# A change to a kernel

A Trainium2 kernel in raw Bass. Each change is traced through the code before it is run; then its result is given, and at the end why.

## The inputs

From the reference program:

~~~python
kernel_name = 'mk_xattn_ffn_d1_seqx_r4_8e2e26'
~~~

The reference program's inputs, by name, type and shape:

~~~text
x: float32 [4, 512, 256]
ctx_768: float32 [4, 512, 192]
L0_xattn_Wq: float32 [256, 256]
L0_xattn_bq: float32 [256]
L0_xattn_Wk: float32 [192, 256]
L0_xattn_bk: float32 [256]
L0_xattn_Wv: float32 [192, 256]
L0_xattn_bv: float32 [256]
L0_ffn_Wr: float32 [8, 256]
L0_ffn_W1: float32 [8, 1024, 256]
L0_ffn_b1: float32 [8, 1024]
L0_ffn_W2: float32 [8, 256, 1024]
L0_ffn_b2: float32 [8, 256]
~~~

## The kernel

This version passes the check below. Parts that the changes do not touch are left out, as marked.

~~~python
import math
from contextlib import ExitStack
import concourse.bass as bass
from concourse import mybir
F32 = mybir.dt.float32
F16 = mybir.dt.float16
BF16 = mybir.dt.bfloat16
I32 = mybir.dt.int32
ALU = mybir.AluOpType
ACT = mybir.ActivationFunctionType
AX = mybir.AxisListType
P = 128
B, LQ, D = 4, 512, 256
LK, TXT = 512, 192
E, M = 8, 1024
EPS = 1e-5
LEAST = -3e38
SCALE = float(D) ** -0.5
QT = LQ // P
KT = LK // P
NT = B * QT
DC = D // P
MC = M // P
TXT2 = TXT - P
N = NT * P
META = 4
ROW = D + META
TR = 2 * P
REGION = TR + N
UNITS = 2 * E
RING = 3
QUARTERS = 4
MQ = MC // QUARTERS
EARLY = -(-(2 * (B - 1) * LQ - E * (TR - 1)) // TR)
BLOCKS = (2 * N - EARLY * TR + E * (P - 1)) // P
SINGLES = E - 1
PAIRS = (BLOCKS - SINGLES) // 2
LATE = PAIRS + SINGLES
SLOTS = EARLY + LATE
SEG = 2 * E
XB = 2
MB = 4
def expert_tiles():
    pairs = [(s,) for s in range(EARLY + PAIRS)]
    singles = list(range(EARLY + PAIRS, SLOTS))
    return pairs + [tuple(singles[k:k + 2]) for k in range(0, SINGLES, 2)]
TILES = expert_tiles()
NTILES = len(TILES)
def is_pair(t):
    return TILES[t][0] < EARLY + PAIRS
def halves(t):
    return 2 if is_pair(t) else len(TILES[t])
BEFORE = [sum(halves(k) for k in range(t)) for t in range(NTILES + 1)]
def projection_order():
    def steps(name, b, count):
        return [(name, b, k) for k in range(count)]
    order = steps("k", 0, DC) + steps("v", 0, KT) + steps("xt", 0, DC) + steps("q", 0, DC)
    for b in range(B):
        u = QT * b
        if b:
            order += steps("sum", u - 1, 1) + steps("x2t", b - 1, DC) + steps("logits", b - 1, 1)
        order += steps("sum", u, 1)
        if b + 1 < B:
            order += steps("k", b + 1, DC) + steps("sum", u + 1, 1) + steps("xt", b + 1, DC)
            order += steps("v", b + 1, KT) + steps("sum", u + 2, 1) + steps("q", b + 1, DC)
        if b:
            order += steps("rank", b - 1, 1)
    order += steps("sum", UNITS - 3, 1) + steps("sum", UNITS - 2, 1) + steps("sum", UNITS - 1, 1)
    order += steps("x2t", B - 1, DC) + steps("logits", B - 1, 1) + steps("rank", B - 1, 1)
    return {use: n for n, use in enumerate(order)}
def taken_by_vector(use, n):
    return use[0] == "rank" or (use[0] in ("v", "q") and n % 2 == 1)
def build(nc, x, ctxT, Wq, bq, Wk, bk, Wv, bv, WrT, W1T, b1, W2T, b2, rows, out):
    uses = projection_order()
    with ExitStack() as ctx:
        def psum(name, shape, dt=F32):
            return ctx.enter_context(nc.psum_tensor(name, shape, dt))
        def sem(name):
            return ctx.enter_context(nc.semaphore(name))
        def sb(name, shape, dt=F32, scope=ctx):
            return scope.enter_context(nc.sbuf_tensor(name, shape, dt))
        w1h = sb("w1h", [P, E, DC * M], F16)
        w1l = sb("w1l", [P, E, DC * M], F16)
        w2h = sb("w2h", [P, E, MC * D], F16)
        w2l = sb("w2l", [P, E, MC * D], F16)
        ident = sb("ident", [P, P])
        before = sb("before", [P, P], BF16)
# ... lines 88 to 93 left out
        lane = sb("lane", [P, 2])
        spare = sb("spare", [P, 2], I32)
        b1_sb = sb("b1_sb", [P, E, MC])
# ... lines 97 to 108 left out
        up = sb("up", [P, UNITS, 2], I32)
        down = sb("down", [P, UNITS, 2], I32)
# ... lines 111 to 114 left out
        expert_of = sb("expert_of", [P, SLOTS], I32)
        row_of = sb("row_of", [P, SLOTS], I32)
        rank_of = sb("rank_of", [P, SLOTS])
        again = sb("again", [P, SLOTS])
        have, whole, units, pairs = (sb(name, [P, E], I32) for name in ("have", "whole", "units", "pairs"))
# ... lines 120 to 149 left out
        xm = sb("xm", [P, MB, 2, META])
        gates = sb("gates", [P, 4, 2])
        attn = ExitStack()
        def sa(name, shape, dt=F32):
            return sb(name, shape, dt, attn)
# ... lines 155 to 178 left out
        gh = sm("gh", [P, 2, MC, TR], F16)
        gl = sm("gl", [P, 2, MC, TR], F16)
        xT = sm("xT", [P, XB, 2 * DC, TR], F16)
# ... lines 182 to 189 left out
        h_ps = [s_ps[0], s_ps[1], t_ps[0], t_ps[1]]
        y_ps = o_ps
# ... lines 192 to 235 left out
        tables_ready = sem("tables_ready")
# ... lines 237 to 239 left out
        xt_in = [sem(f"xt_in{i}") for i in range(XB)]
        meta_in = [sem(f"meta_in{i}") for i in range(MB)]
        h_full = sem("h_full")
        g_ready = sem("g_ready")
        gs_ready = sem("gs_ready")
        y_full = sem("y_full")
        y_ready = sem("y_ready")
        g_high = sem("g_high")
        y_biased = sem("y_biased")
        gated = sem("gated")
# ... lines 250 to 252 left out
        def unit_tiles(u):
            e = u // 2
            return (w1h[:, e, :], w1l[:, e, :]) if u % 2 == 0 else (w2h[:, e, :], w2l[:, e, :])
        def rows_in(t):
            return 16 * sum(len(TILES[k]) for k in range(t % XB, t + 1, XB))
        def metas_in(t):
            return 16 * sum(len(TILES[k]) for k in range(t % MB, t + 1, MB))
        block = ctx.enter_context(nc.Block())
        @block.sync
        def _(sp):
            def load_unit(u):
                if u >= RING:
                    sp.wait_ge(low_ready, u - RING + 1)
                src = W1T[u // 2] if u % 2 == 0 else W2T[u // 2]
                c = DC if u % 2 == 0 else MC
                sp.dma_start(staged[:, u % RING, :].rearrange("p (c n) -> p c n", c=c),
                             src.rearrange("(c p) n -> p c n", p=P)).then_inc(staged_in[u % RING], 16)
            def load_ctx(b):
                if b:
                    sp.wait_ge(proj_full, uses["v", b - 1, KT - 1] + 1)
                sp.dma_start(ctx_sb[:, 0, :], ctxT[b, 0:P, :]).then_inc(ctx_in, 16)
                sp.dma_start(ctx_sb[0:TXT2, 1, :], ctxT[b, P:TXT, :]).then_inc(ctx_in, 16)
            sp.dma_start(wk_sb[:, 0, :], Wk[0:P, :]).then_inc(wk_in, 16)
            sp.dma_start(wk_sb[0:TXT2, 1, :], Wk[P:TXT, :]).then_inc(wk_in, 16)
            load_ctx(0)
            sp.dma_start(x_sb[:, 0, :, :], x[0].rearrange("(t p) d -> p t d", p=P)).then_inc(x_in[0], 16)
            sp.dma_start(wv_sb[:, 0, :], Wv[0:P, :]).then_inc(w_in, 16)
            sp.dma_start(wv_sb[0:TXT2, 1, :], Wv[P:TXT, :]).then_inc(w_in, 16)
            sp.dma_start(wq_sb[:], Wq.rearrange("(c p) n -> p c n", p=P)).then_inc(w_in, 16)
            sp.dma_start(x_sb[:, 1, :, :], x[1].rearrange("(t p) d -> p t d", p=P)).then_inc(x_in[1], 16)
            sp.dma_start(wr_sb[:], WrT.rearrange("(c p) n -> p c n", p=P)).then_inc(wr_in, 16)
            for u in range(RING):
                load_unit(u)
            load_ctx(1)
            for u in range(RING, UNITS):
                if u % QT == 1 and u // QT + 1 < B:
                    load_ctx(u // QT + 1)
                load_unit(u)
            def load_rows(t):
                if t >= XB:
                    sp.wait_ge(h_full, QUARTERS * (t - XB + 1))
                if t >= MB:
                    sp.wait_ge(added, 16 * BEFORE[t - MB + 1])
                wide = TR if is_pair(t) else P
                for r, slot in enumerate(TILES[t]):
                    first = sp.value_load(row_of[0:1, slot:slot + 1], min_val=0, max_val=E * REGION - wide)
                    sp.dma_start_transpose(xT[:, t % XB, :, r * P:r * P + wide],
                                           rows[bass.ds(first, wide), 0:D].bitcast(F16)).then_inc(xt_in[t % XB], 16)
                    sp.dma_start(xm[:, t % MB, r:r + wide // P, :],
                                 rows[bass.ds(first, wide), D:ROW].rearrange("(h p) d -> p h d", p=P)).then_inc(meta_in[t % MB], 16)
            sp.wait_ge(tables_ready, 1)
            sp.wait_ge(pads_set, 16 * E)
            sp.wait_ge(sent[0], 16 * QT * 4)
            sp.wait_ge(sent[1], 16 * QT * 2)
            load_rows(0)
            load_rows(1)
            sp.wait_ge(low_ready, UNITS)
            sp.dma_start(b2_sb[:], b2.partition_broadcast(P)).then_inc(b2_in, 16)
            for t in range(2, EARLY):
                load_rows(t)
            sp.wait_ge(tables_ready, 2)
            for i in range(2):
                sp.wait_ge(sent[i], 16 * QT * 4)
            for t in range(EARLY, NTILES):
                load_rows(t)
            sp.wait_ge(spare_set, 16)
            sp.wait_ge(stored, 16 * B)
            sp.wait_ge(added, 16 * BEFORE[NTILES])
        @block.gpsimd
        def _(pool):
# ... lines 323 to 381 left out
            def second_over_first(b):
                pool.wait_ge(gap_ready, b + 1)
                nc.gpsimd.tensor_tensor(ratio[:], euler[:], gap[:], ALU.pow).then_inc(ratio_ready, 1)
            def send_rows(b, k):
                pool.wait_ge(gate_ready, b + 1)
                pool.wait_ge(row_split, 2 * (b + 1))
                for q in range(QT):
                    pool.indirect_dma_start(out=rows, out_offset=bass.IndirectOffsetOnAxis(ap=place[:, b, k, q:q + 1], axis=0),
                                            in_=send[b % 2][:, q, :], in_offset=None).then_inc(sent[b % 2], 16)
            rsqrt(0, 0, ln_var, ln_rstd)
            add_bv(0)
# ... lines 393 to 410 left out
            def scatter(t):
                for r in range(halves(t)):
                    pool.wait_ge(y_ready, BEFORE[t] + r + 1)
                    if r == 0 or not is_pair(t):
                        pool.wait_ge(added, 16 * (BEFORE[t] + r))
                    pool.indirect_dma_start(out=out, out_offset=bass.IndirectOffsetOnAxis(
                                                ap=xm[:, t % MB, r, META - 1:META].bitcast(I32), axis=0),
                                            in_=y2[:, t % 2, r, :], in_offset=None, compute_op=ALU.add).then_inc(added, 16)
            pool.wait_ge(stored, 16 * (B - 1))
            pool.wait_ge(spare_set, 16)
            scatter(0)
            second_over_first(B - 1)
            scatter(1)
            send_rows(B - 1, 0)
            send_rows(B - 1, 1)
            for t in range(2, EARLY):
                scatter(t)
            pool.wait_ge(stored, 16 * B)
            for t in range(EARLY, NTILES):
                scatter(t)
        @block.tensor
        def _(pe):
            pe.wait_ge(wk_in, 32)
            def begin(use):
                n = uses[use]
                if n >= 2:
                    pe.wait_ge(proj_free[n % 2], n // 2)
                return proj[n % 2]
            def taken(use):
                pe.wait_ge(proj_free[uses[use] % 2], uses[use] // 2 + 1)
            part = [P, TXT2]
            def keys(b):
                pe.wait_ge(ctx_in, 32 * (b + 1))
                for c in range(DC):
                    bank = begin(("k", b, c))
# ... lines 446 to 502 left out
            def turn_normal(b):
                pe.wait_ge(xn2_ready, b + 1)
                turn_rows("x2t", b, xn2)
            def logits(b):
                bank = begin(("logits", b, 0))
                taken(("x2t", b, 0))
                taken(("x2t", b, 1))
                for q in range(QT):
                    for c in range(DC):
                        i = nc.tensor.matmul(bank[:, q * E:(q + 1) * E], normT[:, c, q * P:(q + 1) * P],
                                             wr_sb[:, c, :], start=(c == 0), stop=(c == DC - 1))
                i.then_inc(proj_full, 1)
            def ranks(b):
                bank = begin(("rank", b, 0))
                pe.wait_ge(chosen_ready, b + 1)
                m = chosen[:].rearrange("p q e -> p (q e)")
                n = QT * E
                nc.tensor.matmul(bank[:, 0:n], before[:], m, start=True, stop=False, skip_group_check=True)
                for k in range(1, QT):
                    nc.tensor.matmul(bank[:, k * E:n], ones[:], m[:, 0:n - k * E], start=False, stop=False,
                                     skip_group_check=True)
                for k in range(QT):
                    i = nc.tensor.matmul(bank[:, n:n + E], ones[:], m[:, k * E:(k + 1) * E], start=False,
                                         stop=(k == QT - 1), skip_group_check=True)
                i.then_inc(proj_full, 1)
            def add_all(u):
                pe.wait_ge(squared, u + 1)
                bank = begin(("sum", u, 0))
                nc.tensor.matmul(bank[:, 0:2], ones32[:], sq[:, u, :], start=True, stop=True).then_inc(proj_full, 1)
# ... lines 532 to 573 left out
            add_all(UNITS - 3)
            add_all(UNITS - 2)
            add_all(UNITS - 1)
            def hidden(t, experts):
                pe.wait_ge(xt_in[t % XB], rows_in(t))
                wide = TR if is_pair(t) else P
                for m in range(MC):
                    if t and m % MQ == 0:
                        pe.wait_ge(g_ready, (t - 1) * QUARTERS + (m // MQ + 1))
                    for r, e in enumerate(experts):
                        k = 0
                        for w, x_at in ((w1h, 0), (w1h, DC), (w1l, 0)):
                            for c in range(DC):
                                at = c * M + m * P
                                to = (m % MQ) * TR + r * P
                                i = nc.tensor.matmul(h_ps[m // MQ][:, to:to + wide],
                                                     w[:, bass.ds(e, 1), at:at + P].rearrange("p a n -> p (a n)"),
                                                     xT[:, t % XB, x_at + c, r * P:r * P + wide],
                                                     start=(k == 0), stop=(k == 3 * DC - 1))
                                k += 1
                    if m % MQ == MQ - 1:
                        i.then_inc(h_full, 1)
            def second(t, experts):
                for chunks in (range(0, MC - MQ), range(MC - MQ, MC)):
                    for r in range(halves(t)):
                        e = experts[0] if is_pair(t) else experts[r]
                        if chunks[0] == 0 and t:
                            pe.wait_ge(y_ready, BEFORE[t - 1] + r + 1)
                        for m in chunks:
                            if r == 0 and m % MQ == 0:
                                pe.wait_ge(gs_ready, t * QUARTERS + (m // MQ + 1))
                            parts = ((gh, w2h), (gh, w2l), (gl, w2h))
                            for k, (l, w) in enumerate(parts):
                                i = nc.tensor.matmul(y_ps[r][:, 0:D], l[:, t % 2, m, r * P:(r + 1) * P],
                                                     w[:, bass.ds(e, 1), m * D:(m + 1) * D].rearrange("p a n -> p (a n)"),
                                                     start=(m == 0 and k == 0), stop=(m == MC - 1 and k == 2))
                        if chunks[-1] == MC - 1:
                            i.then_inc(y_full, 1)
            def experts_of(t):
                return [pe.value_load(expert_of[0:1, s:s + 1], min_val=0, max_val=E - 1) for s in TILES[t]]
            pe.wait_ge(tables_ready, 1)
            now = experts_of(0)
            pe.wait_ge(low_ready, UNITS)
            hidden(0, now)
            turn_normal(B - 1)
            logits(B - 1)
            for t in range(NTILES):
                then = None
                if t + 1 < NTILES:
                    if t + 1 == EARLY:
                        pe.wait_ge(tables_ready, 2)
                    then = experts_of(t + 1)
                    hidden(t + 1, then)
                if t == 0:
                    ranks(B - 1)
                second(t, now)
                now = then
        @block.scalar
        def _(act):
            act.dma_start(bk_sb[:], bk).then_inc(bk_in, 16)
            act.dma_start(bq_sb[:], bq).then_inc(b_in, 16)
            act.dma_start(b1_sb[:], b1).then_inc(b_in, 16)
            act.dma_start(bv_sb[:], bv.partition_broadcast(P)).then_inc(b_in, 16)
            act.wait_ge(bk_in, 16)
            def take(use, out_ap, in_ap, bias=None, scale=1.0):
                n = uses[use]
                if taken_by_vector(use, n):
                    return
                act.wait_ge(proj_full, n + 1)
                if bias is None:
                    nc.scalar.activation(out_ap, in_ap, ACT.Copy, scale=scale).then_inc(proj_free[n % 2], 1)
                else:
                    nc.scalar.activation(out_ap, in_ap, ACT.Identity, bias=bias, scale=scale).then_inc(proj_free[n % 2], 1)
            def soft(b, q):
                n = QT * b + q
                act.wait_ge(max_ready, n + 1)
                if n >= 2:
                    act.wait_ge(t_full, n - 1)
                nc.scalar.activation(probs[:, n % 2, :], s_ps[n % 2][:, 0:LK], ACT.Exp, bias=negmax[:, n:n + 1],
                                     accum_out=rowsum[:, n:n + 1]).then_inc(p_ready, 1)
# ... lines 654 to 739 left out
            high(UNITS - 1)
            nc.scalar.activation(warm[:, 1:2], warm[:, 0:1], ACT.Gelu).then_inc(warmed, 1)
            act.wait_ge(warmed, 1)
            act.wait_ge(tables_ready, 1)
            def gelus(t):
                experts = [act.value_load(expert_of[0:1, s:s + 1], min_val=0, max_val=E - 1) for s in TILES[t]]
                wide = TR if is_pair(t) else P
                for s in range(QUARTERS):
                    act.wait_ge(h_full, t * QUARTERS + (s + 1))
                    if t:
                        act.wait_ge(gs_ready, (t - 1) * QUARTERS + (s + 1))
                    for m in range(s * MQ, (s + 1) * MQ):
                        for r, e in enumerate(experts):
                            at = (m % MQ) * TR + r * P
                            i = nc.scalar.activation(g[:, m, r * P:r * P + wide], h_ps[s][:, at:at + wide], ACT.Gelu,
                                                     bias=b1_sb[:, bass.ds(e, 1), m:m + 1].rearrange("p a n -> p (a n)"),
                                                     scale=down[:, bass.ds(e * 2, 1), 0:1].rearrange("p a n -> p (a n)").bitcast(F32))
                    i.then_inc(g_ready, 1)
            for t in range(NTILES):
                if t == EARLY:
                    act.wait_ge(tables_ready, 2)
                gelus(t)
                if t == 0:
# ... lines 763 to 765 left out
        def _(dve):
            links = [0]
            def link(ins):
                links[0] += 1
                ins.then_inc(chain, 1)
                dve.wait_ge(chain, links[0])
            def set_out():
                dve.wait_ge(b_in, 48)
                dve.wait_ge(consts, 1)
                nc.vector.tensor_scalar(bqs_sb[:], bq_sb[:], SCALE, None, ALU.mult).then_inc(bqs_ready, 1)
                link(nc.vector.tensor_tensor(b1q[:], b1_sb[:], b1_sb[:], ALU.mult))
                link(nc.vector.tensor_scalar(b1q[:], b1q[:], 4.0, None, ALU.mult))
# ... lines 778 to 812 left out
            def ln2_apply(b):
                dve.wait_ge(ln2_rstd, b + 1)
                if b:
                    dve.wait_ge(proj_full, uses["x2t", b - 1, 1] + 1)
                    dve.wait_ge(row_split, 2 * b)
                for q in range(QT):
                    i = normal(1, b, q, xn2[:, q, :], x_sb[:, b % 2, q, :])
                i.then_inc(xn2_ready, 1)
# ... lines 821 to 857 left out
            def route_logits(b):
                n = uses["logits", b, 0]
                dve.wait_ge(proj_free[n % 2], n // 2 + 1)
                link(nc.vector.tensor_reduce(top[:], lg[:], AX.X, ALU.max))
                link(nc.vector.tensor_tensor(less_top[:], lg[:], wide(top[:]), ALU.subtract))
            def route_first(b):
                link(nc.vector.scalar_tensor_tensor(out=first_at[:], in0=less_top[:], scalar=0.0, in1=rank8[:],
                                                    op0=ALU.is_equal, op1=ALU.mult))
                link(nc.vector.tensor_reduce(first8[:], first_at[:], AX.X, ALU.max))
                link(nc.vector.tensor_tensor(first_one[:], rank8[:], wide(first8[:]), ALU.is_equal))
            def route_second(b):
                link(nc.vector.scalar_tensor_tensor(out=others[:], in0=first_one[:], scalar=LEAST,
                                                    in1=less_top[:], op0=ALU.mult, op1=ALU.add))
                nc.vector.tensor_reduce(gap[:], others[:], AX.X, ALU.max).then_inc(gap_ready, 1)
                dve.wait_ge(gap_ready, b + 1)
                link(nc.vector.tensor_tensor(second_at[:], others[:], wide(gap[:]), ALU.is_equal))
                link(nc.vector.tensor_tensor(second_at[:], second_at[:], rank8[:], ALU.mult))
                link(nc.vector.tensor_reduce(second8[:], second_at[:], AX.X, ALU.max))
                link(nc.vector.tensor_tensor(second_one[:], rank8[:], wide(second8[:]), ALU.is_equal))
                nc.vector.tensor_tensor(chosen[:], first_one[:], second_one[:], ALU.add).then_inc(chosen_ready, 1)
            def route_gates(b):
                if b >= 2:
                    dve.wait_ge(sent[b % 2], 32 * QT * (b // 2))
                if b == 0:
                    dve.wait_ge(pads_set, 16 * E)
                    dve.wait_ge(spare_set, 16)
                to = send[b % 2][:, :, D:ROW]
                nc.vector.tensor_copy(to[:, :, 2], first8[:])
                nc.vector.tensor_copy(to[:, :, 3].bitcast(I32), token[:, QT * b:QT * (b + 1)])
                dve.wait_ge(ratio_ready, b + 1)
                link(nc.vector.tensor_scalar(exp_sum[:], ratio[:], 1.0, None, ALU.add))
                link(nc.vector.reciprocal(exp_inv[:], exp_sum[:]))
                nc.vector.tensor_copy(to[:, :, 0], exp_inv[:])
                nc.vector.tensor_tensor(to[:, :, 1], ratio[:], exp_inv[:], ALU.mult)
            def route_places(b):
                n = uses["rank", b, 0]
                bank = proj[n % 2]
                dve.wait_ge(proj_full, n + 1)
                ahead = nextrow[:, b, :].unsqueeze(1).to_broadcast([P, QT, E])
                link(nc.vector.tensor_tensor(next_at[:], bank[:, 0:QT * E].rearrange("p (q e) -> p q e", e=E), ahead, ALU.add))
                nc.vector.tensor_tensor(nextrow[:, b + 1, :], bank[:, QT * E:QT * E + E], nextrow[:, b, :],
                                        ALU.add).then_inc(proj_free[n % 2], 1)
                nc.vector.tensor_tensor(place_of[:, 0], next_at[:], first_one[:], ALU.mult)
                link(nc.vector.tensor_tensor(place_of[:, 1], next_at[:], second_one[:], ALU.mult))
                link(nc.vector.tensor_reduce(place_sum[:], place_of[:], AX.X, ALU.add))
                nc.vector.tensor_copy(place[:, b, :, :], place_sum[:]).then_inc(gate_ready, 1)
# ... lines 904 to 994 left out
            def late_table():
                end = nextrow[:, B, :]
                link(nc.vector.scalar_tensor_tensor(out=have[:], in0=end, scalar=float(P - 1), in1=rest[:],
                                                    op0=ALU.add, op1=ALU.subtract))
                nc.vector.tensor_scalar(units[:], have[:], P.bit_length() - 1, None, ALU.logical_shift_right)
                link(nc.vector.tensor_scalar(pairs[:], have[:], P.bit_length(), None, ALU.logical_shift_right))
                nc.vector.tensor_copy(odd[:], units[:])
                link(nc.vector.tensor_scalar(lens[:, 0:E], pairs[:], 2.0, None, ALU.mult))
                nc.vector.tensor_reduce(pair_sum[:], lens[:, 0:E], AX.X, ALU.add)
                link(nc.vector.tensor_tensor(lens[:, E:SEG], odd[:], lens[:, 0:E], ALU.subtract))
                nc.vector.tensor_scalar(pair_sum[:], pair_sum[:], 0.5, None, ALU.mult)
                link(nc.vector.tensor_tensor_scan(last_seg[:], lens[:], none[:], 0.0, ALU.add, ALU.add))
                link(nc.vector.tensor_tensor(first_seg[:], last_seg[:], lens[:], ALU.subtract))
                link(nc.vector.scalar_tensor_tensor(out=late_pos[:], in0=slot_min[:], scalar=pair_sum[:], in1=slot_add[:],
                                                    op0=ALU.min, op1=ALU.add))
                link(nc.vector.tensor_tensor(late_hot[:], per_slot(late_pos[:], LATE, SEG), per_part(last_seg[:], LATE, SEG), ALU.is_ge))
                nc.vector.tensor_tensor(odd[:], lens[:, 0:E], first_seg[:, E:SEG], ALU.subtract)
                nc.vector.scalar_tensor_tensor(out=seg_row[:, 0:E], in0=first_seg[:, 0:E], scalar=-float(P), in1=rest[:],
                                               op0=ALU.mult, op1=ALU.add)
                link(nc.vector.tensor_reduce(late_seg[:], late_hot[:], AX.X, ALU.add))
                nc.vector.scalar_tensor_tensor(out=seg_row[:, E:SEG], in0=odd[:], scalar=float(P), in1=rest[:],
                                               op0=ALU.mult, op1=ALU.add)
                link(nc.vector.tensor_scalar(late_seg[:], late_seg[:], float(SEG - 1), None, ALU.min))
                nc.vector.tensor_copy(seg_end[:].rearrange("p (k e) -> p k e", k=2), per_part(end, 2, E))
                link(nc.vector.tensor_tensor(late_hot[:], per_slot(late_seg[:], LATE, SEG), per_part(seg_no[:], LATE, SEG), ALU.is_equal))
                nc.vector.tensor_tensor(late_row[:], late_hot[:], per_part(seg_row[:], LATE, SEG), ALU.mult)
                link(nc.vector.tensor_tensor(late_end[:], late_hot[:], per_part(seg_end[:], LATE, SEG), ALU.mult))
                nc.vector.tensor_reduce(late_at[:], late_row[:], AX.X, ALU.add)
                link(nc.vector.tensor_reduce(late_stop[:], late_end[:], AX.X, ALU.add))
                nc.vector.scalar_tensor_tensor(out=late_offset[:], in0=late_pos[:], scalar=float(P), in1=late_at[:],
                                               op0=ALU.mult, op1=ALU.add)
                link(nc.vector.tensor_tensor(late_stop[:], late_stop[:], slot_wide[:], ALU.subtract))
                nc.vector.tensor_scalar(late_back[:], late_seg[:], float(E), -float(E), ALU.is_ge, ALU.mult)
                link(nc.vector.tensor_tensor(late_start[:], late_offset[:], late_stop[:], ALU.min))
                link(nc.vector.tensor_tensor(late_expert[:], late_seg[:], late_back[:], ALU.add))
                nc.vector.tensor_copy(expert_of[:, EARLY:SLOTS], late_expert[:])
                nc.vector.tensor_scalar(rank_of[:, EARLY:SLOTS], late_expert[:], -1.0, float(E), ALU.mult, ALU.add)
                nc.vector.tensor_tensor(again[:, EARLY:SLOTS], late_offset[:], late_start[:], ALU.subtract)
                nc.vector.tensor_copy(row_of[:, EARLY:SLOTS], late_start[:]).then_inc(tables_ready, 1)
            aggregate(1, B - 1, stats2_ready, ln2_var)
            early_table()
# ... lines 1036 to 1042 left out
            for u in range(0, UNITS, 2):
                nc.vector.tensor_tensor(undo[:, u // 2:u // 2 + 1], down[:, u, 1:2].bitcast(F32),
                                        down[:, u + 1, 0:1].bitcast(F32), ALU.mult)
            dve.wait_ge(tables_ready, 1)
            def split(t, s, experts):
                dve.wait_ge(g_ready, t * QUARTERS + (s + 1))
                m = slice(s * MQ, (s + 1) * MQ)
                wide = TR if is_pair(t) else P
                scales = [up[:, bass.ds(e * 2, 1), 1:2].rearrange("p a n -> p (a n)").bitcast(F32) for e in experts]
                for r, by in enumerate(scales):
                    n = slice(r * P, r * P + wide)
                    i = nc.vector.tensor_scalar(gh[:, t % 2, m, n], g[:, m, n], by, None, ALU.mult)
                i.then_inc(g_high, 1)
                dve.wait_ge(g_high, t * QUARTERS + (s + 1))
                for r, by in enumerate(scales):
                    n = slice(r * P, r * P + wide)
                    i = nc.vector.scalar_tensor_tensor(out=gl[:, t % 2, m, n], in0=g[:, m, n], scalar=by, in1=gh[:, t % 2, m, n],
                                                       op0=ALU.mult, op1=ALU.subtract)
                i.then_inc(gs_ready, 1)
            def gate(t):
                dve.wait_ge(meta_in[t % MB], metas_in(t))
                for k, slot in enumerate(TILES[t]):
                    n = slice(0, 2) if is_pair(t) else slice(k, k + 1)
                    rank = rank_of[:, slot:slot + 1]
                    first, second, choice = (xm[:, t % MB, n, c] for c in range(3))
                    nc.vector.scalar_tensor_tensor(out=gates[:, 0, n], in0=choice, scalar=rank, in1=first,
                                                   op0=ALU.is_equal, op1=ALU.mult)
                    link(nc.vector.scalar_tensor_tensor(out=gates[:, 1, n], in0=choice, scalar=rank, in1=second,
                                                        op0=ALU.not_equal, op1=ALU.mult))
                    link(nc.vector.tensor_tensor(gates[:, 2, n], gates[:, 0, n], gates[:, 1, n], ALU.add))
                    i = nc.vector.scalar_tensor_tensor(out=gates[:, 3, n], in0=lane[:, 0:halves(t) if is_pair(t) else 1],
                                                       scalar=again[:, slot:slot + 1], in1=gates[:, 2, n],
                                                       op0=ALU.is_ge, op1=ALU.mult)
                i.then_inc(gated, 1)
            def result(t, r, e):
                dve.wait_ge(y_full, BEFORE[t] + r + 1)
                nc.vector.scalar_tensor_tensor(out=y1[:, r, :], in0=y_ps[r][:, 0:D], scalar=undo[:, bass.ds(e, 1)],
                                               in1=b2_sb[:, bass.ds(e, 1), :].rearrange("p a n -> p (a n)"),
                                               op0=ALU.mult, op1=ALU.add).then_inc(y_biased, 1)
                dve.wait_ge(y_biased, BEFORE[t] + r + 1)
                nc.vector.tensor_scalar(y2[:, t % 2, r, :], y1[:, r, :], gates[:, 3, r:r + 1], None,
                                        ALU.mult).then_inc(y_ready, 1)
            def results(t, experts):
                gate(t)
                if t >= 2:
                    dve.wait_ge(added, 16 * BEFORE[t - 1])
                dve.wait_ge(gated, t + 1)
                for r in range(halves(t)):
                    result(t, r, experts[0] if is_pair(t) else experts[r])
            def splits(t):
                if t == EARLY:
                    dve.wait_ge(tables_ready, 2)
                experts = [dve.value_load(expert_of[0:1, s:s + 1], min_val=0, max_val=E - 1) for s in TILES[t]]
                for s in range(QUARTERS):
                    split(t, s, experts)
                return experts
            ln2_apply(B - 1)
            now = splits(0)
            dve.wait_ge(b2_in, 16)
            route_logits(B - 1)
            route_first(B - 1)
            route_second(B - 1)
            for t in range(NTILES):
                then = splits(t + 1) if t + 1 < NTILES else None
                results(t, now)
                now = then
                if t == 0:
                    route_gates(B - 1)
                    route_places(B - 1)
                if t == 1:
                    late_table()
def kernel(x, ctx_768, L0_xattn_Wq, L0_xattn_bq, L0_xattn_Wk, L0_xattn_bk, L0_xattn_Wv, L0_xattn_bv,
           L0_ffn_Wr, L0_ffn_W1, L0_ffn_b1, L0_ffn_W2, L0_ffn_b2):
    import numpy as np
    from concourse import bacc
    from concourse.bass_utils import run_bass_kernel_spmd
    def lay(a, *axes):
        a = np.asarray(a)
        return np.ascontiguousarray(a.transpose(*axes) if axes else a)
    arrays = {
        "x": lay(x),
        "ctxT": lay(ctx_768, 0, 2, 1),
        "Wq": lay(L0_xattn_Wq),
        "bq": lay(np.asarray(L0_xattn_bq).reshape(DC, P), 1, 0),
        "Wk": lay(L0_xattn_Wk),
        "bk": lay(np.asarray(L0_xattn_bk).reshape(DC, P), 1, 0),
        "Wv": lay(L0_xattn_Wv),
        "bv": lay(L0_xattn_bv),
        "WrT": lay(L0_ffn_Wr, 1, 0),
        "W1T": lay(L0_ffn_W1, 0, 2, 1),
        "b1": lay(np.asarray(L0_ffn_b1).reshape(E, MC, P), 2, 0, 1),
        "W2T": lay(L0_ffn_W2, 0, 2, 1),
        "b2": lay(L0_ffn_b2),
    }
    nc = bacc.Bacc("TRN2", target_bir_lowering=False, num_devices=1)
    args = [nc.dram_tensor(n, a.shape, mybir.dt.from_np(a.dtype), kind="ExternalInput").ap() for n, a in arrays.items()]
    out = nc.dram_tensor("out", (N + TR, D), F32, kind="ExternalOutput").ap()
    rows = nc.dram_tensor("rows", (E * REGION, ROW), F32).ap()
    build(nc, *args, rows, out)
    r = run_bass_kernel_spmd(nc, [arrays], core_ids=[0])
    return r.results[0]["out"][:N].reshape(B, LQ, D)
~~~

## The check

Each version is built for the chip and then run in the instruction-level simulator with its race detector on. The run must end, and the outputs must be finite and agree with the reference within bounds. A version can fail by a data race, a semaphore race, a deadlock, NaN or inf, wrong values, a read of memory that it has not written, or a refusal by the build. The simulator fills memory that was never written with NaN and refuses most reads of bytes that still belong to an earlier tile.

## Change 1, to the kernel above

~~~diff
--- before.py
+++ after.py
@@ -29,8 +29,7 @@
 REGION = TR + N
 UNITS = 2 * E
 RING = 3
-QUARTERS = 4
-MQ = MC // QUARTERS
+MQ = MC // 4
 EARLY = -(-(2 * (B - 1) * LQ - E * (TR - 1)) // TR)
 BLOCKS = (2 * N - EARLY * TR + E * (P - 1)) // P
 SINGLES = E - 1
@@ -41,16 +40,24 @@
 XB = 2
 MB = 4
 def expert_tiles():
-    pairs = [(s,) for s in range(EARLY + PAIRS)]
+    pairs = list(range(EARLY + PAIRS))
     singles = list(range(EARLY + PAIRS, SLOTS))
-    return pairs + [tuple(singles[k:k + 2]) for k in range(0, SINGLES, 2)]
+    alone = EARLY + PAIRS - SINGLES - 1
+    return pairs[:alone] + [s for both in zip(pairs[alone:-1], singles) for s in both] + pairs[-1:]
 TILES = expert_tiles()
 NTILES = len(TILES)
 def is_pair(t):
-    return TILES[t][0] < EARLY + PAIRS
+    return TILES[t] < EARLY + PAIRS
 def halves(t):
-    return 2 if is_pair(t) else len(TILES[t])
+    return 2 if is_pair(t) else 1
+def width(t):
+    return P * halves(t)
+def chunks(t):
+    return MQ * 2 // halves(t)
+def groups(t):
+    return MC // chunks(t)
 BEFORE = [sum(halves(k) for k in range(t)) for t in range(NTILES + 1)]
+GROUPS = [sum(groups(k) for k in range(t)) for t in range(NTILES + 1)]
 def projection_order():
     def steps(name, b, count):
         return [(name, b, k) for k in range(count)]
@@ -254,9 +261,11 @@
             e = u // 2
             return (w1h[:, e, :], w1l[:, e, :]) if u % 2 == 0 else (w2h[:, e, :], w2l[:, e, :])
         def rows_in(t):
-            return 16 * sum(len(TILES[k]) for k in range(t % XB, t + 1, XB))
+            return 16 * (t // XB + 1)
         def metas_in(t):
-            return 16 * sum(len(TILES[k]) for k in range(t % MB, t + 1, MB))
+            return 16 * (t // MB + 1)
+        def split_of(t, m):
+            return GROUPS[t] + m // chunks(t) + 1
         block = ctx.enter_context(nc.Block())
         @block.sync
         def _(sp):
@@ -290,16 +299,15 @@
                 load_unit(u)
             def load_rows(t):
                 if t >= XB:
-                    sp.wait_ge(h_full, QUARTERS * (t - XB + 1))
+                    sp.wait_ge(h_full, GROUPS[t - XB + 1])
                 if t >= MB:
                     sp.wait_ge(added, 16 * BEFORE[t - MB + 1])
-                wide = TR if is_pair(t) else P
-                for r, slot in enumerate(TILES[t]):
-                    first = sp.value_load(row_of[0:1, slot:slot + 1], min_val=0, max_val=E * REGION - wide)
-                    sp.dma_start_transpose(xT[:, t % XB, :, r * P:r * P + wide],
-                                           rows[bass.ds(first, wide), 0:D].bitcast(F16)).then_inc(xt_in[t % XB], 16)
-                    sp.dma_start(xm[:, t % MB, r:r + wide // P, :],
-                                 rows[bass.ds(first, wide), D:ROW].rearrange("(h p) d -> p h d", p=P)).then_inc(meta_in[t % MB], 16)
+                slot, wide = TILES[t], width(t)
+                first = sp.value_load(row_of[0:1, slot:slot + 1], min_val=0, max_val=E * REGION - wide)
+                sp.dma_start_transpose(xT[:, t % XB, :, 0:wide],
+                                       rows[bass.ds(first, wide), 0:D].bitcast(F16)).then_inc(xt_in[t % XB], 16)
+                sp.dma_start(xm[:, t % MB, 0:halves(t), :],
+                             rows[bass.ds(first, wide), D:ROW].rearrange("(h p) d -> p h d", p=P)).then_inc(meta_in[t % MB], 16)
             sp.wait_ge(tables_ready, 1)
             sp.wait_ge(pads_set, 16 * E)
             sp.wait_ge(sent[0], 16 * QT * 4)
@@ -411,7 +419,7 @@
             def scatter(t):
                 for r in range(halves(t)):
                     pool.wait_ge(y_ready, BEFORE[t] + r + 1)
-                    if r == 0 or not is_pair(t):
+                    if r == 0:
                         pool.wait_ge(added, 16 * (BEFORE[t] + r))
                     pool.indirect_dma_start(out=out, out_offset=bass.IndirectOffsetOnAxis(
                                                 ap=xm[:, t % MB, r, META - 1:META].bitcast(I32), axis=0),
@@ -574,47 +582,45 @@
             add_all(UNITS - 3)
             add_all(UNITS - 2)
             add_all(UNITS - 1)
-            def hidden(t, experts):
-                pe.wait_ge(xt_in[t % XB], rows_in(t))
-                wide = TR if is_pair(t) else P
-                for m in range(MC):
-                    if t and m % MQ == 0:
-                        pe.wait_ge(g_ready, (t - 1) * QUARTERS + (m // MQ + 1))
-                    for r, e in enumerate(experts):
-                        k = 0
-                        for w, x_at in ((w1h, 0), (w1h, DC), (w1l, 0)):
-                            for c in range(DC):
-                                at = c * M + m * P
-                                to = (m % MQ) * TR + r * P
-                                i = nc.tensor.matmul(h_ps[m // MQ][:, to:to + wide],
-                                                     w[:, bass.ds(e, 1), at:at + P].rearrange("p a n -> p (a n)"),
-                                                     xT[:, t % XB, x_at + c, r * P:r * P + wide],
-                                                     start=(k == 0), stop=(k == 3 * DC - 1))
-                                k += 1
-                    if m % MQ == MQ - 1:
-                        i.then_inc(h_full, 1)
-            def second(t, experts):
-                for chunks in (range(0, MC - MQ), range(MC - MQ, MC)):
-                    for r in range(halves(t)):
-                        e = experts[0] if is_pair(t) else experts[r]
-                        if chunks[0] == 0 and t:
-                            pe.wait_ge(y_ready, BEFORE[t - 1] + r + 1)
-                        for m in chunks:
-                            if r == 0 and m % MQ == 0:
-                                pe.wait_ge(gs_ready, t * QUARTERS + (m // MQ + 1))
-                            parts = ((gh, w2h), (gh, w2l), (gl, w2h))
-                            for k, (l, w) in enumerate(parts):
-                                i = nc.tensor.matmul(y_ps[r][:, 0:D], l[:, t % 2, m, r * P:(r + 1) * P],
-                                                     w[:, bass.ds(e, 1), m * D:(m + 1) * D].rearrange("p a n -> p (a n)"),
-                                                     start=(m == 0 and k == 0), stop=(m == MC - 1 and k == 2))
-                        if chunks[-1] == MC - 1:
-                            i.then_inc(y_full, 1)
-            def experts_of(t):
-                return [pe.value_load(expert_of[0:1, s:s + 1], min_val=0, max_val=E - 1) for s in TILES[t]]
+            def hidden(t, e, piece):
+                m, part = piece // 2, piece % 2
+                if piece == 0:
+                    pe.wait_ge(xt_in[t % XB], rows_in(t))
+                group = GROUPS[t] + m // chunks(t)
+                if m % chunks(t) == 0 and part == 0 and group >= 4:
+                    pe.wait_ge(g_ready, group - 3)
+                to = (m % chunks(t)) * width(t)
+                for k in range(part * 3, part * 3 + 3):
+                    w, x_at = ((w1h, 0), (w1h, DC), (w1l, 0))[k // DC]
+                    c = k % DC
+                    at = c * M + m * P
+                    i = nc.tensor.matmul(h_ps[group % 4][:, to:to + width(t)],
+                                         w[:, bass.ds(e, 1), at:at + P].rearrange("p a n -> p (a n)"),
+                                         xT[:, t % XB, x_at + c, 0:width(t)],
+                                         start=(k == 0), stop=(k == 3 * DC - 1))
+                if m % chunks(t) == chunks(t) - 1 and part == 1:
+                    i.then_inc(h_full, 1)
+            def second(t, e, r, m):
+                if m == 0 and t:
+                    last = max(k for k in range(t) if halves(k) > r)
+                    pe.wait_ge(y_biased, BEFORE[last] + r + 1)
+                if r == 0 and m % chunks(t) == 0:
+                    pe.wait_ge(gs_ready, split_of(t, m))
+                parts = ((gh, w2h), (gh, w2l), (gl, w2h))
+                for k, (l, w) in enumerate(parts):
+                    i = nc.tensor.matmul(y_ps[r][:, 0:D], l[:, t % 2, m, r * P:(r + 1) * P],
+                                         w[:, bass.ds(e, 1), m * D:(m + 1) * D].rearrange("p a n -> p (a n)"),
+                                         start=(m == 0 and k == 0), stop=(m == MC - 1 and k == 2))
+                if m == MC - 1:
+                    i.then_inc(y_full, 1)
+            def expert(t):
+                slot = TILES[t]
+                return pe.value_load(expert_of[0:1, slot:slot + 1], min_val=0, max_val=E - 1)
             pe.wait_ge(tables_ready, 1)
-            now = experts_of(0)
+            now = expert(0)
             pe.wait_ge(low_ready, UNITS)
-            hidden(0, now)
+            for piece in range(2 * MC):
+                hidden(0, now, piece)
             turn_normal(B - 1)
             logits(B - 1)
             for t in range(NTILES):
@@ -622,11 +628,16 @@
                 if t + 1 < NTILES:
                     if t + 1 == EARLY:
                         pe.wait_ge(tables_ready, 2)
-                    then = experts_of(t + 1)
-                    hidden(t + 1, then)
-                if t == 0:
-                    ranks(B - 1)
-                second(t, now)
+                    then = expert(t + 1)
+                each = 2 // halves(t)
+                for r in range(halves(t)):
+                    for m in range(MC):
+                        if t + 1 < NTILES:
+                            for piece in range(each * (r * MC + m), each * (r * MC + m + 1)):
+                                hidden(t + 1, then, piece)
+                        second(t, now, r, m)
+                    if t == 0 and r == 0:
+                        ranks(B - 1)
                 now = then
         @block.scalar
         def _(act):
@@ -742,18 +753,18 @@
             act.wait_ge(warmed, 1)
             act.wait_ge(tables_ready, 1)
             def gelus(t):
-                experts = [act.value_load(expert_of[0:1, s:s + 1], min_val=0, max_val=E - 1) for s in TILES[t]]
-                wide = TR if is_pair(t) else P
-                for s in range(QUARTERS):
-                    act.wait_ge(h_full, t * QUARTERS + (s + 1))
+                slot = TILES[t]
+                e = act.value_load(expert_of[0:1, slot:slot + 1], min_val=0, max_val=E - 1)
+                for s in range(groups(t)):
+                    group = GROUPS[t] + s
+                    act.wait_ge(h_full, group + 1)
                     if t:
-                        act.wait_ge(gs_ready, (t - 1) * QUARTERS + (s + 1))
-                    for m in range(s * MQ, (s + 1) * MQ):
-                        for r, e in enumerate(experts):
-                            at = (m % MQ) * TR + r * P
-                            i = nc.scalar.activation(g[:, m, r * P:r * P + wide], h_ps[s][:, at:at + wide], ACT.Gelu,
-                                                     bias=b1_sb[:, bass.ds(e, 1), m:m + 1].rearrange("p a n -> p (a n)"),
-                                                     scale=down[:, bass.ds(e * 2, 1), 0:1].rearrange("p a n -> p (a n)").bitcast(F32))
+                        act.wait_ge(gs_ready, split_of(t - 1, (s + 1) * chunks(t) - 1))
+                    for m in range(s * chunks(t), (s + 1) * chunks(t)):
+                        at = (m % chunks(t)) * width(t)
+                        i = nc.scalar.activation(g[:, m, 0:width(t)], h_ps[group % 4][:, at:at + width(t)], ACT.Gelu,
+                                                 bias=b1_sb[:, bass.ds(e, 1), m:m + 1].rearrange("p a n -> p (a n)"),
+                                                 scale=down[:, bass.ds(e * 2, 1), 0:1].rearrange("p a n -> p (a n)").bitcast(F32))
                     i.then_inc(g_ready, 1)
             for t in range(NTILES):
                 if t == EARLY:
@@ -1044,36 +1055,26 @@
                 nc.vector.tensor_tensor(undo[:, u // 2:u // 2 + 1], down[:, u, 1:2].bitcast(F32),
                                         down[:, u + 1, 0:1].bitcast(F32), ALU.mult)
             dve.wait_ge(tables_ready, 1)
-            def split(t, s, experts):
-                dve.wait_ge(g_ready, t * QUARTERS + (s + 1))
-                m = slice(s * MQ, (s + 1) * MQ)
-                wide = TR if is_pair(t) else P
-                scales = [up[:, bass.ds(e * 2, 1), 1:2].rearrange("p a n -> p (a n)").bitcast(F32) for e in experts]
-                for r, by in enumerate(scales):
-                    n = slice(r * P, r * P + wide)
-                    i = nc.vector.tensor_scalar(gh[:, t % 2, m, n], g[:, m, n], by, None, ALU.mult)
-                i.then_inc(g_high, 1)
-                dve.wait_ge(g_high, t * QUARTERS + (s + 1))
-                for r, by in enumerate(scales):
-                    n = slice(r * P, r * P + wide)
-                    i = nc.vector.scalar_tensor_tensor(out=gl[:, t % 2, m, n], in0=g[:, m, n], scalar=by, in1=gh[:, t % 2, m, n],
-                                                       op0=ALU.mult, op1=ALU.subtract)
-                i.then_inc(gs_ready, 1)
+            def split(t, s, e):
+                dve.wait_ge(g_ready, GROUPS[t] + s + 1)
+                m, n = slice(s * chunks(t), (s + 1) * chunks(t)), slice(0, width(t))
+                by = up[:, bass.ds(e * 2, 1), 1:2].rearrange("p a n -> p (a n)").bitcast(F32)
+                nc.vector.tensor_scalar(gh[:, t % 2, m, n], g[:, m, n], by, None, ALU.mult).then_inc(g_high, 1)
+                dve.wait_ge(g_high, GROUPS[t] + s + 1)
+                nc.vector.scalar_tensor_tensor(out=gl[:, t % 2, m, n], in0=g[:, m, n], scalar=by, in1=gh[:, t % 2, m, n],
+                                               op0=ALU.mult, op1=ALU.subtract).then_inc(gs_ready, 1)
             def gate(t):
                 dve.wait_ge(meta_in[t % MB], metas_in(t))
-                for k, slot in enumerate(TILES[t]):
-                    n = slice(0, 2) if is_pair(t) else slice(k, k + 1)
-                    rank = rank_of[:, slot:slot + 1]
-                    first, second, choice = (xm[:, t % MB, n, c] for c in range(3))
-                    nc.vector.scalar_tensor_tensor(out=gates[:, 0, n], in0=choice, scalar=rank, in1=first,
-                                                   op0=ALU.is_equal, op1=ALU.mult)
-                    link(nc.vector.scalar_tensor_tensor(out=gates[:, 1, n], in0=choice, scalar=rank, in1=second,
-                                                        op0=ALU.not_equal, op1=ALU.mult))
-                    link(nc.vector.tensor_tensor(gates[:, 2, n], gates[:, 0, n], gates[:, 1, n], ALU.add))
-                    i = nc.vector.scalar_tensor_tensor(out=gates[:, 3, n], in0=lane[:, 0:halves(t) if is_pair(t) else 1],
-                                                       scalar=again[:, slot:slot + 1], in1=gates[:, 2, n],
-                                                       op0=ALU.is_ge, op1=ALU.mult)
-                i.then_inc(gated, 1)
+                slot, n = TILES[t], slice(0, halves(t))
+                rank = rank_of[:, slot:slot + 1]
+                first, second, choice = (xm[:, t % MB, n, c] for c in range(3))
+                nc.vector.scalar_tensor_tensor(out=gates[:, 0, n], in0=choice, scalar=rank, in1=first,
+                                               op0=ALU.is_equal, op1=ALU.mult)
+                link(nc.vector.scalar_tensor_tensor(out=gates[:, 1, n], in0=choice, scalar=rank, in1=second,
+                                                    op0=ALU.not_equal, op1=ALU.mult))
+                link(nc.vector.tensor_tensor(gates[:, 2, n], gates[:, 0, n], gates[:, 1, n], ALU.add))
+                nc.vector.scalar_tensor_tensor(out=gates[:, 3, n], in0=lane[:, n], scalar=again[:, slot:slot + 1],
+                                               in1=gates[:, 2, n], op0=ALU.is_ge, op1=ALU.mult).then_inc(gated, 1)
             def result(t, r, e):
                 dve.wait_ge(y_full, BEFORE[t] + r + 1)
                 nc.vector.scalar_tensor_tensor(out=y1[:, r, :], in0=y_ps[r][:, 0:D], scalar=undo[:, bass.ds(e, 1)],
@@ -1082,35 +1083,43 @@
                 dve.wait_ge(y_biased, BEFORE[t] + r + 1)
                 nc.vector.tensor_scalar(y2[:, t % 2, r, :], y1[:, r, :], gates[:, 3, r:r + 1], None,
                                         ALU.mult).then_inc(y_ready, 1)
-            def results(t, experts):
+            def results_begin(t):
                 gate(t)
                 if t >= 2:
                     dve.wait_ge(added, 16 * BEFORE[t - 1])
                 dve.wait_ge(gated, t + 1)
-                for r in range(halves(t)):
-                    result(t, r, experts[0] if is_pair(t) else experts[r])
-            def splits(t):
-                if t == EARLY:
-                    dve.wait_ge(tables_ready, 2)
-                experts = [dve.value_load(expert_of[0:1, s:s + 1], min_val=0, max_val=E - 1) for s in TILES[t]]
-                for s in range(QUARTERS):
-                    split(t, s, experts)
-                return experts
+            def expert(t):
+                slot = TILES[t]
+                return dve.value_load(expert_of[0:1, slot:slot + 1], min_val=0, max_val=E - 1)
+            now = expert(0)
             ln2_apply(B - 1)
-            now = splits(0)
+            for s in range(groups(0)):
+                split(0, s, now)
             dve.wait_ge(b2_in, 16)
             route_logits(B - 1)
             route_first(B - 1)
             route_second(B - 1)
             for t in range(NTILES):
-                then = splits(t + 1) if t + 1 < NTILES else None
-                results(t, now)
-                now = then
+                then = None
+                if t + 1 < NTILES:
+                    if t + 1 == EARLY:
+                        dve.wait_ge(tables_ready, 2)
+                    then = expert(t + 1)
+                    for s in range(groups(t + 1) // 2):
+                        split(t + 1, s, then)
+                results_begin(t)
+                if is_pair(t):
+                    result(t, 0, now)
+                if t + 1 < NTILES:
+                    for s in range(groups(t + 1) // 2, groups(t + 1)):
+                        split(t + 1, s, then)
                 if t == 0:
                     route_gates(B - 1)
                     route_places(B - 1)
+                result(t, halves(t) - 1, now)
                 if t == 1:
                     late_table()
+                now = then
 def kernel(x, ctx_768, L0_xattn_Wq, L0_xattn_bq, L0_xattn_Wk, L0_xattn_bk, L0_xattn_Wv, L0_xattn_bv,
            L0_ffn_Wr, L0_ffn_W1, L0_ffn_b1, L0_ffn_W2, L0_ffn_b2):
     import numpy as np
~~~

### Trace

1. Hunks, in order.
- Constants: `QUARTERS` goes; `MQ = MC // 4` stays 2.
- Tiles: `TILES` becomes a flat list of slots; `width`, `chunks`, `groups`, `GROUPS` are new.
- `rows_in`, `metas_in`, `split_of`: wait values for `xt_in`, `meta_in`, `gs_ready`.
- `load_rows`: one transpose into `xT` and one load into `xm` per tile; waits on `h_full` and `added`.
- `scatter`: the `added` wait only for `r == 0`.
- PE: `hidden` in half-accumulation pieces over `h_ps[group % 4]`; `second` per `(r, m)`, waiting on `y_biased` instead of `y_ready`; both interleaved; `ranks(B - 1)` after the `r == 0` pass of tile 0.
- ACT: `gelus` by group, one expert.
- DVE: `split`, `gate` simplified; `results` cut into `results_begin` and `result`, with splits and the routing of batch 3 placed between the results.

2. Constants. EARLY = ceil(1032/256) = 5. BLOCKS = 3832 // 128 = 29, SINGLES = 7, PAIRS = 11, SLOTS = 23. `alone` = 16 - 7 - 1 = 8. TILES is 0..7, then 8,16,9,17,...,14,22, then 15: 8 + 14 + 1 = 23 tiles, every slot once. Tile 5 is slot 5, so the `t == EARLY` waits still precede the first late slot. Tiles 9, 11, ..., 21 are single; 22 is a pair.

3. Do the groups fit and rotate? A pair has 2 chunks of 256 columns, a single 4 chunks of 128; both fill 512 fp32, one 2 KiB bank. GROUPS runs 0,4,...,32,36,38,42,... Group 36 (tile 9) takes bank 0 after group 32; its wait is `g_ready >= 33`, the gelu of group 32. The last group, of tile 22, has the same distance of four. Closed by `pe.wait_ge(g_ready, group - 3)`.

4. Is a `hidden` accumulation broken by its split? Part 0 runs k = 0,1,2 and part 1 runs k = 3,4,5, with `second` matmuls into `y_ps[r]` between them. The Trainium skill's PSUM page says a starting matmul clears bits only in its own bank and quadrants. Within an `h_ps` bank the next chunk starts after k = 5 of the previous chunk, so sums already complete are not accumulated again. k//DC gives w1h/0, w1h/DC, w1l/0, as before.

5. Piece count. `each` is 1 for a pair and 2 for a single; both give 16 pieces of the next tile. For t = 0, r = 0: pieces 0..7 cover m = 0..3, groups 4 and 5; r = 1 covers groups 6 and 7. For a single t, eight m of two pieces each cover all 16. The last tile issues none.

6. Are `xT` and `xm` reloaded too early? `load_rows(2)` waits `h_full >= GROUPS[1]` = 4; `load_rows(11)` waits GROUPS[10] = 38, all of tile 9. Each tile adds 16 to `xt_in[t % 2]`, matching 16*(t//2+1); the `h_full` wait orders one load after the use of the previous one in that buffer. For `xm`, tile 4 waits `added` 16*BEFORE[1] = 32, both scatters of tile 0. No early reload.

7. `g` across tile kinds: tile 9 (single), s = 0 writes m 0..3 and waits `split_of(8, 3)` = 32+1+1 = 34, two groups of tile 8. Tile 10 (pair), s = 0 waits `split_of(9, 1)` = 37. Both cover the chunks overwritten. `gh`/`gl` slot t%2 is rewritten only after an `h_full` of the next tile but one, whose matmuls follow `second` of the old tile on PE, where matmuls finish in program order.

8. `y_ps[r]` and `y_biased`: tile 10 with r = 1 finds `last` = 8 and waits BEFORE[8]+2 = 18, the PSUM read of that half. The reading instruction carries the increment, so the bank is free. `y1[:, r, :]` has lost the ordering by `y_ready`; but before the next write of the same half, the `link` waits in `gate` sit on later DVE instructions in a strict FIFO, so the older read has finished.

9. The halves of a pair are scattered without an `added` wait between them, as before for pairs; a single waits at r = 0 for all earlier ones. `gate` operands `lane[:, n]` and `gates[:, 3, n]` have equal widths, 2 or 1.

10. Does the moved routing keep progress? DVE for t = 0: splits of groups 4 and 5, `results_begin(0)`, `result(0, 0, now)`, splits of groups 6 and 7, then `route_gates(B - 1)`, `route_places(B - 1)`, and only then `result(0, 1, now)`. `result(0, 0)` raises `y_ready` to 1; `result(0, 1)` would raise it to 2.

11. What does `route_gates(3)` wait for? `dve.wait_ge(ratio_ready, b + 1)`, so 4. The increment is in `second_over_first(b)` on Pool, whose b = 3 call is printed after `scatter(0)`.

12. What does `scatter(0)` need? Tile 0 is a pair, so halves = 2. r = 0 waits `y_ready >= 1`, met. r = 1 executes `pool.wait_ge(y_ready, BEFORE[t] + r + 1)` = 0 + 1 + 1 = 2. The only increment of `y_ready` to 2 is `result(0, 1)`, which on DVE stands behind `ratio_ready >= 4`.

13. Can anything break this cycle? Pool runs its stream in order, so `second_over_first(3)` is not reached while the wait for `y_ready >= 2` stands. Lines 393 to 410 are left out; a call there for b = 3 would need `gap_ready` 4 and would make the printed call a repeat, so batches 0 to 2 give `ratio_ready` 3. In the previous order `results(0, now)` produced both halves before `route_gates(3)`, so Pool could go on. The Pool order was not moved by any hunk.

14. The other engines: PE finishes `second(0, now, 1, 7)`, then in iteration 1 meets `y_biased` waits and stops when those for half 1 of tile 0 are not met. SP stops at an `added` or `sent` wait. None of them increments `ratio_ready` or `y_ready`.

15. Weighing. The index, bank and buffer changes checked hold. The cycle is DVE at `ratio_ready >= 4`, Pool at `y_ready >= 2`, each raised only by what follows the other's wait. It does not depend on timing or data. No race or wrong value was found ahead of it. The forecast is a deadlock in tile 0.

Verdict before the run: it deadlocks (chance of passing: 2 in 100).

### Result

The version deadlocked.

~~~text
DeadlockException: Deadlock detected!
simulate(): machine quiescent with 25 timeline(s) still parked — deadlock:
  core 0 I-10674: parked on SemWait { wait: SyncWait { sync_type: semaphore, id: 134, ant_name: Some("ratio_ready"), wait_mode: sem_ge_imm, wait_value: Some(4), wait_reg: None }, receive_overhead_ns: 7 }
  core 0 I-193: parked on SemWait { wait: SyncWait { sync_type: semaphore, id: 159, ant_name: Some("h_full"), wait_mode: sem_ge_imm, wait_value: Some(12), wait_reg: None }, receive_overhead_ns: 0 }
  core 0 I-2252: parked on SemWait { wait: SyncWait { sync_type: semaphore, id: 165, ant_name: Some("y_biased"), wait_mode: sem_ge_imm, wait_value: Some(2), wait_reg: None }, receive_overhead_ns: 29 }
[cut]
~~~

## Trying a fix

Steps 10 to 13 found this. `ratio_ready` 4 is DVE's wait in `route_gates(3)`; `y_biased` 2 is PE's in tile 1, half 1; `h_full` 12 is `load_rows(4)`. Pool's line is cut. Issuing the ratio before `scatter(0)` keeps the new DVE order.

~~~diff
--- before.py
+++ after.py
@@ -427,6 +427,6 @@
             pool.wait_ge(stored, 16 * (B - 1))
             pool.wait_ge(spare_set, 16)
+            second_over_first(B - 1)
             scatter(0)
-            second_over_first(B - 1)
             scatter(1)
             send_rows(B - 1, 0)
~~~

`gap_ready` reaches 4 before DVE's tile loop, so Pool can raise `ratio_ready` to 4 without `y_ready`. PE issues `ranks(B - 1)` after half 0, so `route_places` also proceeds and `result(0, 1)` follows. No count changes, and the ratio shares no buffer with the scatter. The remaining risk is a fault that the deadlock hid, such as the reuse of `y1` under `y_biased` or the single tiles; the printed waits appear to cover both. Chance of passing: 85 in 100.

The patched version passed the check.

The run confirms that, with the ratio issued first, the whole check passes and finds no fault behind the deadlock; the patched version was not run on a chip. The patch cures the fault and keeps every hunk of the change. It adds no wait and cannot hold `scatter(0)` back at `gap_ready`: DVE issues `route_second(B - 1)` before any result, so `gap_ready` reaches 4 before `scatter(0)` can find `y_ready` at 1. No other printed place needs mending.

## Why change 1 failed

The deciding rule comes from the code: each of the two increments stands, in its own stream, behind a wait that only the other's increment can meet. In the earlier kernel `results(0, now)` issued both halves before `route_gates(B - 1)`, which protected the Pool order. A chip would hang too. The Trainium skill's page on debugging hangs names unsatisfiable semaphore waits as a cause; this was not run on a chip.

The trace in hindsight. The cause was reached; steps 10 to 13 decided it. Step 14 is wrong where it says "SP stops at an `added` or `sent` wait". By the code SP passes `load_rows(2)` and `load_rows(3)` (values 4 and 8) and parks in `load_rows(4)` at `h_full >= 12`, before its `added` wait; PE had reached 10. Step 13 leaned on left-out lines for batches 0 to 2, and the printed wait for 4 fits it. The failing run shows that nothing unseen raised `ratio_ready` to 4, and the patched version passes with only the Pool order changed.

To carry over. When work on one in-order engine is moved ahead of another increment of that engine, as here between two halves of a result, list each wait in the moved block and check that the stream raising it does not first need, directly or through other streams, the increment now placed behind it.
